# A change to a kernel

A Trainium2 kernel in Tile for eight cores. Each change is traced through the code before it is run; then its result is given, and at the end why.

## The reference

~~~python
import numpy as np
import jax
import jax.numpy as jnp
def _softmax(x, axis=-1):
    return jax.nn.softmax(x, axis=axis)
def _gelu(x):
    return jax.nn.gelu(x, approximate=True)
def _silu(x):
    return jax.nn.silu(x)
def _sigmoid(x):
    return jax.nn.sigmoid(x)
def _layernorm(x, axis=-1, eps=1e-05):
    m = jnp.mean(x, axis=axis, keepdims=True)
    v = jnp.var(x, axis=axis, keepdims=True)
    return (x - m) / jnp.sqrt(v + eps)
def _scatter_add(tgt, idx, src, axis=0):
    return tgt.at[idx].add(src)
def _segment_sum(src, seg, n):
    return jax.ops.segment_sum(src, seg, n)
kernel_name = 'mk_adaln_d1_jaxref_r8_9ac680'
def setup_float32(seed: int=0):
    np.random.seed(seed)
    _w = jnp.asarray
    def _L0_attn_setup():
        import jax, jax.numpy as jnp
        import numpy as np
        B, S, D = (1, 512, 128)
        H, W = (16, 64)
        HD = D // H
        key = jax.random.key(0)
        k1, k2, k3 = jax.random.split(key, 3)
        x = jax.random.normal(k1, (B, S, D), dtype=jnp.float32)
        w_qkv = jax.random.normal(k2, (D, 3 * D), dtype=jnp.float32) * 0.02
        w_out = jax.random.normal(k3, (D, D), dtype=jnp.float32) * 0.02
        return {'x': x, 'w_qkv': w_qkv, 'w_out': w_out}
    _L0_attn_in = _L0_attn_setup()
    def _L0_ffn_setup():
        import jax, jax.numpy as jnp
        import numpy as np
        DIM = 128
        HID = 352
        E = 8
        TOPK = 2
        B, S = (4, 128)
        key = jax.random.key(0)
        k_x, k_g, k1, k2, k3 = jax.random.split(key, 5)
        scale_d = 1.0 / np.sqrt(DIM)
        scale_h = 1.0 / np.sqrt(HID)
        return {'x': jax.random.normal(k_x, (B, S, DIM), dtype=jnp.float32), 'Wg': jax.random.normal(k_g, (E, DIM), dtype=jnp.float32) * scale_d, 'W1': jax.random.normal(k1, (E, HID, DIM), dtype=jnp.float32) * scale_d, 'W3': jax.random.normal(k3, (E, HID, DIM), dtype=jnp.float32) * scale_d, 'W2': jax.random.normal(k2, (E, DIM, HID), dtype=jnp.float32) * scale_h}
    _L0_ffn_in = _L0_ffn_setup()
    _L0_c = _w((lambda *s: np.random.randn(*s).astype(np.float32) * 0.05)(8, 128))
    _L0_wmod = _w((lambda *s: np.random.randn(*s).astype(np.float32) * 0.05)(128, 6 * 128) * 128 ** (-0.5))
    _d = {'L0_attn_x': _L0_attn_in['x'], 'L0_attn_w_qkv': _L0_attn_in['w_qkv'], 'L0_attn_w_out': _L0_attn_in['w_out'], 'L0_ffn_Wg': _L0_ffn_in['Wg'], 'L0_ffn_W1': _L0_ffn_in['W1'], 'L0_ffn_W3': _L0_ffn_in['W3'], 'L0_ffn_W2': _L0_ffn_in['W2'], 'L0_c': _L0_c, 'L0_wmod': _L0_wmod}
    _x0 = _d['L0_attn_x']
    _d['L0_attn_x'] = jax.random.normal(jax.random.fold_in(jax.random.key(0), 1), (8, 256, 128), dtype=_x0.dtype)
    del _x0
    return _d
def reference_float32(L0_attn_x, L0_attn_w_qkv, L0_attn_w_out, L0_ffn_Wg, L0_ffn_W1, L0_ffn_W3, L0_ffn_W2, L0_c, L0_wmod):
    def _L0_attn_ref(x, w_qkv, w_out):
        import jax, jax.numpy as jnp
        import numpy as np
        B, S, D = (1, 512, 128)
        H, W = (16, 64)
        HD = D // H
        b, s, d = x.shape
        qkv = x @ w_qkv
        q, k, v = jnp.split(qkv, 3, axis=-1)
        to_heads = lambda t: t.reshape(b, s, H, HD).transpose(0, 2, 1, 3)
        q, k, v = map(to_heads, (q, k, v))
        C = s // W
        qc = q.reshape(b, H, C, W, HD)
        kc = k.reshape(b, H, C, W, HD)
        vc = v.reshape(b, H, C, W, HD)
        zero = jnp.zeros_like(kc[:, :, :1])
        k_prev = jnp.concatenate([zero, kc[:, :, :-1]], axis=2)
        v_prev = jnp.concatenate([jnp.zeros_like(vc[:, :, :1]), vc[:, :, :-1]], axis=2)
        kcat = jnp.concatenate([k_prev, kc], axis=3)
        vcat = jnp.concatenate([v_prev, vc], axis=3)
        scores = jnp.einsum('bhcqd,bhckd->bhcqk', qc, kcat) / HD ** 0.5
        wq = jnp.arange(W)
        jk = jnp.arange(2 * W)
        ci = jnp.arange(C)
        causal = wq[:, None] + W >= jk[None, :]
        valid = ci[:, None, None] * W + jk[None, None, :] - W >= 0
        mask = causal[None] & valid
        scores = jnp.where(mask[None, None], scores, -jnp.inf)
        attn = jax.nn.softmax(scores, axis=-1)
        out = jnp.einsum('bhcqk,bhckd->bhcqd', attn, vcat)
        out = out.reshape(b, H, s, HD).transpose(0, 2, 1, 3).reshape(b, s, d)
        return out @ w_out
    def _L0_ffn_ref(x, Wg, W1, W3, W2):
        import jax, jax.numpy as jnp
        import numpy as np
        DIM = 128
        HID = 352
        E = 8
        TOPK = 2
        B, S = (4, 128)
        Bsz, Ssz, D = x.shape
        xt = x.reshape(Bsz * Ssz, D)
        scores = xt @ Wg.T
        top_vals, top_idx = jax.lax.top_k(scores, TOPK)
        weights = jax.nn.softmax(top_vals, axis=-1)
        h1 = jnp.einsum('td,ehd->teh', xt, W1)
        h3 = jnp.einsum('td,ehd->teh', xt, W3)
        expert_out = jnp.einsum('teh,edh->ted', jax.nn.silu(h1) * h3, W2)
        idx = top_idx[:, :, None]
        sel = jnp.take_along_axis(expert_out, idx, axis=1)
        out = jnp.sum(sel * weights[:, :, None], axis=1)
        return out.reshape(Bsz, Ssz, D)
    x = L0_attn_x
    mod = (_silu(L0_c) @ L0_wmod).reshape(L0_c.shape[0], 6, 1, -1)
    sa, ca, ga, sb, cb, gb = (mod[:, 0], mod[:, 1], mod[:, 2], mod[:, 3], mod[:, 4], mod[:, 5])
    ga = (2 * (ga >= 0) - 1) * jnp.maximum(jnp.abs(ga), 0.25)
    gb = (2 * (gb >= 0) - 1) * jnp.maximum(jnp.abs(gb), 0.25)
    h = _layernorm(x, axis=-1) * (1 + ca) + sa
    x = x + ga * _L0_attn_ref(h, L0_attn_w_qkv, L0_attn_w_out)
    h = _layernorm(x, axis=-1) * (1 + cb) + sb
    x = x + gb * _L0_ffn_ref(h, L0_ffn_Wg, L0_ffn_W1, L0_ffn_W3, L0_ffn_W2)
    return x
_drawn_inputs = setup_float32
def setup_float32(seed=0):
    import zlib
    import numpy as np
    out = dict(_drawn_inputs(seed))
    spreads = {}
    factors = {'L0_attn_w_qkv': 8.0, 'L0_attn_w_out': 8.0}
    for name, (base, spread) in spreads.items():
        noise = np.random.default_rng([zlib.crc32(name.encode()), seed]).standard_normal(out[name].shape)
        drawn = base * np.exp(spread * noise) if base else spread * noise
        out[name] = jnp.asarray(drawn.astype(out[name].dtype))
    for name, factor in factors.items():
        out[name] = (out[name] * factor).astype(out[name].dtype)
    return out
def setup_inputs():
    return {k: jnp.asarray(v).astype(jnp.bfloat16) for k, v in setup_float32(0).items()}
def reference(**inputs):
    out = reference_float32(**{k: v.astype(jnp.float32) for k, v in inputs.items()})
    return jax.tree.map(lambda v: v.astype(jnp.bfloat16), out)
~~~

## The kernel

This version passes the check below.

~~~python
import concourse.bass as bass
import concourse.tile as tile
from concourse import mybir
BF = mybir.dt.bfloat16
F32 = mybir.dt.float32
ALU = mybir.AluOpType
AF = mybir.ActivationFunctionType
ET = mybir.EngineType
SH = ("core_a", "core_b", "hbm")
NEG = -1e30
CH = (1, 2, 0)
ORDER = """
ex02 ex00 gps:D q1 ex01 sg m13:F ex03 m11:E vps:G m12:C sc1b xid:A ex12 ab ex13 m10:B sc1a ex10 gab gb
ex11 vm ws11 woutg at0:G rec0 wt20:F wl2A att0 fill1:D at1:E wl0A op0 ws10 lnd1 bn0 wgT rece1 ag0 ln0
att1 fill5:D op1 bc2 c1 c2 bc0 rs0 table xn0 bn1 fill1:D fm1:E fill1:D xp0:F fe fm2:E ag1 h20 fill2:D
rp0:F h1_00:G add1 mx0 h1_04:B h1_01:C pow1 th0 fi ge0 xn1 ab_0 si_00 h1_03:E wr0 xp1:H h21 si_04 IF
wp00:G si_01 wp01:F rp1:H xw00 h1_07:B mx1 ws20 xw01 ge1 h1_05:D si_03 h1_02:C si_05 ab_1 h3_00:G cp_00
th1 h3_01:E h1_09:F h3_03:D gt_01 h3_05:H h3_04:G si_07 y_01 cq_03 cp_04 h3_02:B ws21 wr1 si_02 si_09
gt_05 wp11:E dm_03 xw11 h1_10:D ws01 wp10:H h1_06:G ws00 y_03 h1_08:E xw10 pm_00 si_10 gt_02 h3_09:C
h3_10:F h3_07:D y_00 y_02 si_08 pm_04 gt_09 gt_10 si_06 cp_07 h3_06:E y_04 y_05 h1_11:F pm_07 h3_08:D
h3_11:C ob0 gt_06 gt_08 y_06 y_09 y_10 si_11 y_08 gt_11 y_07 y_11 ob1
""".split()
def input_shard_spec():
    return {
        "L0_attn_x": (SH, None, None),
        "L0_c": (SH, None),
        "L0_ffn_W1": (SH, None, None),
        "L0_ffn_W3": (SH, None, None),
        "L0_ffn_W2": (SH, None, None),
    }
def kernel(tc, ins, outs):
    with tc.sbuf_pool(name="sb", bufs=1) as sb, \
         tc.tile_pool(name="ps", bufs=1, space=bass.MemoryType.PSUM) as pp:
        with tc.manual_schedule(engines={ET.PE, ET.Activation, ET.DVE, ET.Pool}):
            emit(tc, sb, pp, ins, outs[0])
def emit(tc, sb, pp, ins, out_d):
    nc = tc.nc
    V, S, G, T = nc.vector, nc.scalar, nc.gpsimd, nc.tensor
    x_d, c_d, wmod_d = ins["L0_attn_x"], ins["L0_c"], ins["L0_wmod"]
    wqkv_d, wout_d, wg_d = ins["L0_attn_w_qkv"], ins["L0_attn_w_out"], ins["L0_ffn_Wg"]
    w1_d, w3_d, w2_d = ins["L0_ffn_W1"], ins["L0_ffn_W3"], ins["L0_ffn_W2"]
    GRP = [list(range(8))]
    held = [None]
    def bank(tag, name, dt=F32):
        if tag == "keep":
            return held[0]
        k = "ABCDEFGH".index(tag)
        b = big[:, 512 * k:512 * k + 512]
        return b if dt == F32 else b.bitcast(dt)
    def st(shape, dt, name):
        return sb.tile(shape, dt, name=name)
    big = pp.tile([128, 4096], F32, name="big")
    def flat(a):
        return a.rearrange("p a b -> p (a b)")
    S.preload_act_table_set("natural_log_exp_and_others")
    x = st([128, 2, 128], BF, "x")
    nc.sync.dma_start(out=x[:], in_=x_d[0].rearrange("(t p) d -> p t d", p=128))
    ccol = st([128, 1], BF, "ccol")
    nc.scalar.dma_start(out=ccol[:], in_=c_d[:, :].rearrange("o p -> p o"))
    wmod = st([128, 768], BF, "wmod")
    nc.sync.dma_start(out=wmod[:], in_=wmod_d[:, :])
    wqkv = st([128, 384], BF, "wqkv")
    nc.scalar.dma_start(out=wqkv[:], in_=wqkv_d[:, :])
    zb = st([128, 256], BF, "zb")
    V.memset(zb[:], 0.0)
    ident = st([128, 128], BF, "ident")
    V.memset(ident[:], 0.0)
    G.affine_select(out=ident[:], in_=ident[:], compare_op=ALU.not_equal, fill=1.0, base=0,
                    pattern=[[-1, 128]], channel_multiplier=1)
    mk = st([128, 2, 64], BF, "mk")
    V.memset(mk[:], 0.0)
    G.affine_select(out=mk[64:128], in_=mk[64:128], compare_op=ALU.is_ge, fill=NEG, base=0,
                    pattern=[[0, 2], [1, 64]], channel_multiplier=-1)
    mk0 = st([128, 2, 64], BF, "mk0")
    G.tensor_copy(out=mk0[:], in_=mk[:])
    G.memset(mk0[0:64, 0, :], NEG)
    w1r = st([128, 3, 128], BF, "w1r")
    w3r = st([128, 3, 128], BF, "w3r")
    w2r = st([128, 384], BF, "w2r")
    for wr_, wd in ((w1r, w1_d), (w3r, w3_d)):
        V.memset(wr_[96:128], 0.0)
        nc.sync.dma_start(out=wr_[0:117], in_=wd[0, 0:351].rearrange("(p c) d -> p c d", c=3))
    V.memset(w2r[:, 352:384], 0.0)
    nc.sync.dma_start(out=w2r[:, 0:352], in_=w2_d[0])
    for wr_, wd in ((w1r, w1_d), (w3r, w3_d)):
        nc.sync.dma_start(out=wr_[117:118, 0, :], in_=wd[0, 351:352])
    wout = st([128, 128], BF, "wout")
    nc.sync.dma_start(out=wout[:], in_=wout_d[:, :])
    wgr = st([8, 128], BF, "wgr")
    nc.sync.dma_start(out=wgr[:], in_=wg_d[:, :])
    eps = st([128, 1], F32, "eps")
    V.memset(eps[:], 1e-5)
    wqv = st([128, 4, 4, 32], BF, "wqv")
    V.memset(wqv[:], 0.0)
    hT = st([128, 320], BF, "hT")
    V.memset(hT[:, 0:64], 0.0)
    kT = st([128, 320], BF, "kT")
    V.memset(kT[:, 0:64], 0.0)
    om = st([128, 4, 32], BF, "om")
    V.memset(om[:], 0.0)
    for j in range(4):
        V.memset(om[:, j, 8 * j:8 * j + 8], 1.0)
    mhalf = st([128, 1], F32, "mhalf")
    V.memset(mhalf[:], -0.5)
    vm = st([128, 4, 4, 4, 32], BF, "vm")
    G.memset(vm[:, 0:2], 0.0)
    G.memset(vm[:, 2:4], 0.0)
    def fill(n, tag, w=256):
        junk = bank(tag, "junk")
        for _ in range(n):
            T.matmul(junk[:, 0:w], lhsT=zb[:, 0:128], rhs=zb[:, 0:w], start=True, stop=True)
    pt = st([128, 2, 4, 2, 4, 64], BF, "pt")
    B = {}
    def mask(p, g, tag=None, dst=None):
        m = mk0 if p == 0 else mk
        if dst is None:
            dst = B["sp", p, g] = bank(tag, "sp%d" % g)
        T.matmul(dst[:].rearrange("p (c j w) -> p c j w", c=2, j=4), lhsT=ident[:],
                 rhs=m[:].unsqueeze(2).to_broadcast([128, 2, 4, 64]), start=True, stop=False,
                 skip_group_check=True)
    fill(48, "C", 20)
    mask(0, 0, "A")
    mask(0, 1, "B")
    mask(0, 2, "C")
    mask(0, 3, "H")
    fill(2, "E", 64)
    st1 = st([128, 2, 6], F32, "st1")
    mv1 = st([128, 2, 2], F32, "mv1")
    xn1 = st([128, 2, 128], BF, "xn1")
    ec = st([128, 1], F32, "ec")
    e1 = st([128, 1], F32, "e1")
    er = st([128, 1], F32, "er")
    sc1 = st([128, 1], BF, "sc1")
    sc = st([128, 128], BF, "sc")
    l1 = st([128, 2], F32, "l1")
    r1 = st([128, 2], F32, "r1")
    S.activation(ec[:], ccol[:], AF.Exp, scale=-1.0)
    for t in range(2):
        V.bn_stats(out=st1[:, t, :], in_=x[:, t, :])
        if t == 1:
            V.reciprocal(out=er[:], in_=e1[:])
        V.bn_aggr(out=mv1[:, t, :], in_=st1[:, t, :])
        if t == 0:
            V.tensor_scalar(out=e1[:], in0=ec[:], scalar1=1.0, scalar2=None, op0=ALU.add)
        S.activation(l1[:, t:t + 1], mv1[:, t, 1:2], AF.Ln, bias=eps[:])
        S.activation(r1[:, t:t + 1], l1[:, t:t + 1], AF.Exp, scale=-0.5)
    mps = bank("F", "mps")
    mcol = st([128, 4], F32, "mcol")
    for t in range(2):
        if t == 0:
            V.tensor_tensor(out=sc1[:], in0=ccol[:], in1=er[:], op=ALU.mult)
        V.tensor_scalar(out=xn1[:, t, :], in0=x[:, t, :], scalar1=mv1[:, t, 0:1], scalar2=r1[:, t:t + 1],
                        op0=ALU.subtract, op1=ALU.mult)
    for k, j in enumerate((0, 3, 1, 4)):
        T.matmul(mps[:, k:k + 1], lhsT=wmod[:, 128 * j:128 * j + 128], rhs=sc1[:], start=True, stop=True)
    S.copy(mcol[:, 0:2], mps[:, 0:2])
    S.activation(mcol[:, 2:4], mps[:, 2:4], AF.Identity, bias=1.0)
    xt = [bank("G", "xt0", BF), bank("D", "xt1", BF)]
    for t in range(2):
        T.transpose(xt[t][:, 0:128], xn1[:, t, :], ident[:])
        fill(2, "E", 64)
    for t in range(2):
        V.tensor_scalar(out=hT[:, 64 + 128 * t:192 + 128 * t], in0=xt[t][:, 0:128], scalar1=mcol[:, 2:3],
                        scalar2=mcol[:, 0:1], op0=ALU.mult, op1=ALU.add)
    for j in range(4):
        G.tensor_copy(out=wqv[:, j, :, 8 * j:8 * j + 8],
                      in_=wqkv[:, 0:128].rearrange("p (g k) -> p g k", k=32)[:, :, 8 * j:8 * j + 8])
    G.tensor_tensor(out=sc[:], in0=ccol[:, 0:1].to_broadcast([128, 128]), in1=er[:, 0:1].to_broadcast([128, 128]),
                    op=ALU.mult)
    qv = [st([128, 4, 128], BF, "qv%d" % t) for t in range(2)]
    wloc = st([128, 3, 384], BF, "wloc")
    wall = st([128, 3, 8, 384], BF, "wall")
    wcast = tc.collective(replica_groups=GRP, shared_outs=[wall[:]], sems=3)
    cc = wcast.__enter__()
    def bcast(i):
        cc.remote_dma_broadcast_einops(wall[:, i], wloc[:, i], remote_sem=cc.sems[i], repeat="R p f -> S p R f")
        cc.wait_inc(cc.sems[i], 16, acquire=[wall[:, i]])
        if i == CH[-1]:
            wcast.__exit__(None, None, None)
    w2v = w2r[:].rearrange("p (k c) -> p c k", c=3)
    def wt(i, o):
        T.transpose(o[:, 0:128], w1r[:, i, :], ident[:])
        T.transpose(o[:, 128:256], w3r[:, i, :], ident[:])
        T.transpose(o[:, 256:384], w2v[:, i, :], ident[:])
    def kproj(t, kps):
        T.matmul(kps[:, 0:128], lhsT=wqkv[:, 128:256], rhs=hT[:, 64 + 128 * t:192 + 128 * t],
                 start=True, stop=True)
    def qproj(t, j, o):
        T.matmul(o, lhsT=wqv[:, j].rearrange("p g k -> p (g k)"), rhs=hT[:, 64 + 128 * t:192 + 128 * t],
                 start=True, stop=True)
    q0b = bank("G", "q0b")
    q0a = bank("F", "q0a")
    kps = bank("E", "kps")
    for j in range(2):
        qproj(0, j, q0a[:, 128 * j:128 * j + 128])
    kproj(0, kps[:, 0:128])
    for j in range(2):
        qproj(0, 2 + j, q0b[:, 128 * j:128 * j + 128])
    wtA = bank("D", "wtA", BF)
    wt(1, wtA[:, 0:384])
    V.tensor_copy(out=qv[0][:, 0:2, :], in_=q0a[:, 0:256].rearrange("p (j w) -> p j w", j=2))
    S.copy(kT[:, 64:192], kps[:, 0:128])
    kproj(1, kps[:, 128:256])
    S.copy(qv[0][:, 2:4, :], q0b[:, 0:256].rearrange("p (j w) -> p j w", j=2))
    V.tensor_copy(out=wloc[:, 1, :], in_=wtA[:, 0:384])
    S.copy(kT[:, 192:320], kps[:, 128:256])
    bcast(1)
    qv4 = [a[:].rearrange("p j (c w) -> p j c w", w=64) for a in qv]
    atT = st([128, 2, 128], BF, "atT")
    rec = st([128, 2, 128], F32, "rec")
    lnd = st([128, 2, 128], F32, "lnd")
    def scores(p, gs):
        for ci in range(2):
            c = 2 * p + ci
            for g in gs:
                r = slice(32 * g, 32 * g + 32)
                T.matmul(B["sp", p, g][:, 256 * ci:256 * ci + 256].rearrange("p (j w) -> p j w", j=4),
                         lhsT=kT[r, 64 * c:64 * c + 128], rhs=qv4[p][r, :, ci, :], start=False, stop=True,
                         skip_group_check=True)
    def exps(p, g):
        S.activation(pt[:, p, g].rearrange("p c j w -> p (c j w)"), B["sp", p, g][:], AF.Exp, scale=8.0 ** -0.5)
    def attend(p, tag):
        av = B["av", p] = bank(tag, "av")
        for j in range(4):
            for g in range(4):
                T.matmul(av[32 * g:32 * g + 32, 128:256].rearrange("p (c w) -> p c w", c=2), lhsT=om[:, j, :],
                         rhs=pt[:, p, g, :, j, :], start=(j == 0), stop=(j == 3), skip_group_check=True,
                         tile_position=(0, 32 * g))
        for ci in range(2):
            for j in range(4):
                for g in range(4):
                    T.matmul(av[32 * g:32 * g + 32, 64 * ci:64 * ci + 64], lhsT=vm[:, 2 * p + ci, j, g, :],
                             rhs=pt[:, p, g, ci, j, :], start=(j == 0), stop=(j == 3), skip_group_check=True,
                             tile_position=(0, 32 * g))
    def vproj(tag):
        vps = B["vps"] = bank(tag, "vps")
        for c in range(4):
            T.matmul(vps[:, 128 * c:128 * c + 128], lhsT=hT[:, 64 * c:64 * c + 128], rhs=wqkv[:, 256:384],
                     start=True, stop=True)
    def vmask(copy):
        vsrc = B["vps"][:].rearrange("p (c g k) -> p c g k", g=4, k=32)
        for j in range(4):
            copy(out=vm[:, :, j, :, 8 * j:8 * j + 8], in_=vsrc[:, :, :, 8 * j:8 * j + 8])
    def gproj(tag):
        gps = B["gps"] = bank(tag, "gps")
        T.matmul(gps[:, 0:128], lhsT=sc[:], rhs=wmod[:, 256:384], start=True, stop=True)
        T.matmul(gps[:, 128:256], lhsT=sc[:], rhs=wmod[:, 640:768], start=True, stop=True)
    def wtrans(tag):
        w = B["wt"] = bank(tag, "wt0", BF)
        wt(2, w[:, 0:384])
        wt(0, w[:, 384:768])
        T.transpose(w[:, 768:776], wgr[:], ident[0:8, 0:8])
    sg = st([128, 256], F32, "sg")
    ab = st([128, 256], F32, "ab")
    gab = st([128, 256], F32, "gab")
    gb = st([128, 128], BF, "gb")
    woutg = st([128, 128], BF, "woutg")
    wgT = st([128, 8], BF, "wgT")
    xn2 = st([128, 2, 128], BF, "xn2")
    h2T = st([128, 2, 128], BF, "h2T")
    xw = st([128, 2, 8, 128], BF, "xw")
    wps = st([128, 2, 2, 512], BF, "wps")
    sm = [st([128, 64], F32, "sm%d" % t) for t in range(2)]
    wr = st([128, 2, 8], BF, "wr")
    s1 = st([128, 12, 512], BF, "s1")
    gt = st([128, 12, 512], BF, "gt")
    h3s = st([128, 12, 512], BF, "h3s")
    w2g = st([128, 3, 8, 128], BF, "w2g")
    ob = st([128, 2, 128], BF, "ob")
    allo = [st([128, 8, 128], BF, "allo%d" % t) for t in range(2)]
    cf = st([128, 2, 2, 128], BF, "cf")
    one = st([128, 1], BF, "one")
    V.memset(one[:], 1.0)
    ff = st([128, 1], BF, "ff")
    fi = st([1, 1], mybir.dt.int32, "fi")
    def xid(tag):
        B["yb"] = B["yb"] if tag is None else bank(tag, "yb")
        T.matmul(B["yb"][:, 0:256], lhsT=ident[:], rhs=flat(x[:]), start=True, stop=False, skip_group_check=True)
    def Y(t):
        return B["yb"][:, 128 * t:128 * t + 128]
    scores(0, range(4))
    qps1 = bank("E", "qps1")
    for j in range(4):
        qproj(1, j, qps1[:, 128 * j:128 * j + 128])
    OP = {}
    RD = {}
    def add(name, fn, *rd):
        OP[name] = fn
        RD[name] = rd
    for p in range(2):
        for g in range(4):
            add("ex%d%d" % (p, g), lambda tag, p=p, g=g: exps(p, g), ("sp", p, g))
    for g in range(4):
        add("m1%d" % g, lambda tag, g=g: mask(1, g, tag))
    add("sc1a", lambda tag: scores(1, (0, 1)))
    add("sc1b", lambda tag: scores(1, (2, 3)))
    add("vps", vproj)
    add("gps", gproj)
    add("wt20", wtrans)
    add("q1", lambda tag: V.tensor_copy(out=qv[1][:], in_=qps1[:].rearrange("p (j w) -> p j w", j=4)))
    add("vm", lambda tag: vmask(V.tensor_copy), "vps")
    add("vmA", lambda tag: vmask(lambda out, in_: S.copy(out, in_)), "vps")
    add("sg", lambda tag: V.tensor_scalar(out=sg[:], in0=B["gps"][:, 0:256], scalar1=0.0, scalar2=0.5, op0=ALU.is_ge,
                                          op1=ALU.subtract), "gps")
    add("ab", lambda tag: V.tensor_tensor(out=ab[:], in0=B["gps"][:, 0:256], in1=sg[:], op=ALU.mult), "gps")
    add("gab", lambda tag: V.scalar_tensor_tensor(out=gab[:], in0=ab[:], scalar=0.125, in1=sg[:], op0=ALU.max,
                                                  op1=ALU.mult))
    add("woutg", lambda tag: V.scalar_tensor_tensor(out=woutg[:], in0=wout[:], scalar=4.0, in1=gab[:, 0:128],
                                                    op0=ALU.mult, op1=ALU.mult))
    add("gb", lambda tag: G.tensor_scalar(out=gb[:], in0=gab[:, 128:256], scalar1=4.0, scalar2=None, op0=ALU.mult))
    for c, o in ((2, 0), (0, 384)):
        add("wl%d" % c, lambda tag, c=c, o=o: V.tensor_copy(out=wloc[:, c, :], in_=B["wt"][:, o:o + 384]), "wt")
        add("wl%dA" % c, lambda tag, c=c, o=o: S.copy(wloc[:, c, :], B["wt"][:, o:o + 384]), "wt")
        add("bc%d" % c, lambda tag, c=c: bcast(c))
    add("wgT", lambda tag: V.tensor_scalar(out=wgT[:], in0=B["wt"][:, 768:776], scalar1=0.5, scalar2=None,
                                           op0=ALU.mult), "wt")
    add("xid", xid)
    add("table", lambda tag: S.preload_act_table_set("silu_and_others"))
    def h2_act(t):
        S.activation(h2T[:, t, :], B["xp", t][:, 0:128], AF.Identity, scale=mcol[:, 3:4], bias=mcol[:, 1:2])
    def xpose(t, tag):
        xp = B["xp", t] = bank(tag, "xp", BF)
        T.transpose(xp[:, 0:128], xn2[:, t, :], ident[:])
    def rproj(t, tag):
        rp = B["rp", t] = bank(tag, "rp")
        T.matmul(rp[:, 0:8], lhsT=h2T[:, t, :], rhs=wgT[:], start=True, stop=True)
    def wbc(t, i, tag):
        wp = bank(tag, "wp")
        B["wp", t, i] = wp
        for k in range(4):
            T.matmul(wp[:, 128 * k:128 * k + 128], lhsT=wr[:, t, 4 * i + k:4 * i + k + 1].to_broadcast([128, 128]),
                     rhs=ident[:], start=True, stop=True)
    def weigh(t, i, src):
        V.tensor_tensor(out=xw[:, t, 4 * i:4 * i + 4, :], in0=src.rearrange("p (e t) -> p e t", e=4),
                        in1=h2T[:, t, :].unsqueeze(1).to_broadcast([128, 4, 128]), op=ALU.mult)
    for t in range(2):
        def tile_ops(t, s, T_):
            add("at" + T_, lambda tag: attend(t, tag))
            add("rec" + T_, lambda tag: V.reciprocal(out=rec[:, t, :], in_=B["av", t][:, 128:256]), ("av", t))
            add("lnd" + T_, lambda tag: S.activation(lnd[:, t, :], B["av", t][:, 128:256], AF.Ln), ("av", t))
            add("rece" + T_, lambda tag: S.activation(rec[:, t, :], lnd[:, t, :], AF.Exp, scale=-1.0))
            add("att" + T_, lambda tag: V.tensor_tensor(out=atT[:, t, :], in0=B["av", t][:, 0:128], in1=rec[:, t, :],
                                                        op=ALU.mult), ("av", t))
            add("op" + T_, lambda tag: T.matmul(Y(t), lhsT=atT[:, t, :], rhs=woutg[:], start=False, stop=True,
                                                skip_group_check=True))
            add("bn" + T_, lambda tag: V.bn_stats(out=s[:, 0:6], in_=Y(t)))
            add("ag" + T_, lambda tag: V.bn_aggr(out=s[:, 8:10], in_=s[:, 0:6]))
            add("ln" + T_, lambda tag: S.activation(s[:, 10:11], s[:, 9:10], AF.Ln, bias=eps[:]))
            add("rs" + T_, lambda tag: S.activation(s[:, 11:12], s[:, 10:11], AF.Exp, scale=-0.5))
            add("add" + T_, lambda tag: G.tensor_tensor(out=s[:, 10:11], in0=s[:, 9:10], in1=eps[:], op=ALU.add))
            add("pow" + T_, lambda tag: G.tensor_tensor(out=s[:, 11:12], in0=s[:, 10:11], in1=mhalf[:], op=ALU.pow))
            add("xn" + T_, lambda tag: V.tensor_scalar(out=xn2[:, t, :], in0=Y(t), scalar1=s[:, 8:9],
                                                       scalar2=s[:, 11:12], op0=ALU.subtract, op1=ALU.mult))
            add("xp" + T_, lambda tag: xpose(t, tag))
            add("h2" + T_, lambda tag: V.tensor_scalar(out=h2T[:, t, :], in0=B["xp", t][:, 0:128],
                                                       scalar1=mcol[:, 3:4], scalar2=mcol[:, 1:2], op0=ALU.mult,
                                                       op1=ALU.add), ("xp", t))
            add("h2" + T_ + "A", lambda tag: h2_act(t), ("xp", t))
            add("rp" + T_, lambda tag: rproj(t, tag))
            add("mx" + T_, lambda tag: V.max(out=s[:, 16:24], in_=B["rp", t][:, 0:8]), ("rp", t))
            add("th" + T_, lambda tag: S.activation(s[:, 24:25], s[:, 17:18], AF.Tanh, scale=-1.0, bias=s[:, 16:17]))
            add("ge" + T_, lambda tag: V.tensor_scalar(out=s[:, 40:48], in0=B["rp", t][:, 0:8], scalar1=s[:, 17:18],
                                                       scalar2=0.5, op0=ALU.is_ge, op1=ALU.mult), ("rp", t))
            add("ab_" + T_, lambda tag: V.scalar_tensor_tensor(out=s[:, 32:40], in0=B["rp", t][:, 0:8],
                                                               scalar=s[:, 16:17], in1=s[:, 40:48], op0=ALU.is_ge,
                                                               op1=ALU.subtract), ("rp", t))
            add("wr" + T_, lambda tag: V.scalar_tensor_tensor(out=wr[:, t, :], in0=s[:, 32:40], scalar=s[:, 24:25],
                                                              in1=s[:, 40:48], op0=ALU.mult, op1=ALU.add))
            for i in range(2):
                n = T_ + str(i)
                b = ("wp", t, i)
                add("wp" + n, lambda tag, i=i: wbc(t, i, tag))
                add("xw" + n, lambda tag, i=i, b=b: weigh(t, i, B[b][:]), b)
                add("xc" + n, lambda tag, i=i, b=b: S.copy(wps[:, t, i], B[b][:]), b)
                add("xm" + n, lambda tag, i=i: weigh(t, i, wps[:, t, i]))
            add("ob" + T_, lambda tag: (S.copy(ob[:, t, :], Y(t)), store(t)))
            add("ob" + T_ + "D", lambda tag: (V.tensor_copy(out=ob[:, t, :], in_=Y(t)), store(t)))
        tile_ops(t, sm[t], str(t))
    def store(t):
        with tc.collective(replica_groups=GRP, shared_outs=[allo[t][:]], sems=1) as cc:
            cc.remote_dma_broadcast_einops(flat(allo[t][:]), ob[:, t, :], remote_sem=cc.sems[0],
                                           repeat="R (a b) f -> S (R a) (b f)", sizes={"a": 16, "b": 8})
            cc.wait_inc(cc.sems[0], 16, acquire=[allo[t][:]])
        nc.sync.dma_start(out=out_d[:, 128 * t:128 * t + 128, :].rearrange("r (a b) d -> r a (b d)", a=16),
                          in_=flat(allo[t][:]))
    def scale_w2(i, hf):
        G.tensor_tensor(out=w2g[:, i, 4 * hf:4 * hf + 4], in0=wall[:, i, 4 * hf:4 * hf + 4, 256:384],
                        in1=gb[:].unsqueeze(1).to_broadcast([128, 4, 128]), op=ALU.mult)
    def h1_mm(k, t, hf, i, tag):
        h = bank(tag, "h1") if tag else B["h1", k]
        B["h1", k] = h
        for e in range(4):
            T.matmul(h[:, 128 * e:128 * e + 128], lhsT=wall[:, i, 4 * hf + e, 0:128], rhs=h2T[:, t, :],
                     start=True, stop=True)
    def h3_mm(k, t, hf, i, tag):
        h = bank(tag, "h3") if tag else B["h3", k]
        B["h3", k] = h
        for e in range(4):
            T.matmul(h[:, 128 * e:128 * e + 128], lhsT=wall[:, i, 4 * hf + e, 128:256], rhs=xw[:, t, 4 * hf + e, :],
                     start=True, stop=True)
    def y_mm(k, t, hf, i):
        for e in range(4):
            T.matmul(Y(t), lhsT=gt[:, k, 128 * e:128 * e + 128], rhs=w2g[:, i, 4 * hf + e, :], start=False, stop=True,
                     skip_group_check=True)
    for hf in range(2):
        for i in CH:
            add("ws%d%d" % (i, hf), lambda tag, i=i, hf=hf: scale_w2(i, hf))
    for k in range(12):
        def unit(k, t, hf, i):
            K = "_%02d" % k
            add("h1" + K, lambda tag: h1_mm(k, t, hf, i, tag))
            add("si" + K, lambda tag: S.activation(s1[:, k], B["h1", k][:], AF.Silu), ("h1", k))
            add("h3" + K, lambda tag: h3_mm(k, t, hf, i, tag))
            add("gt" + K, lambda tag: V.tensor_tensor(out=gt[:, k], in0=B["h3", k][:], in1=s1[:, k], op=ALU.mult),
                ("h3", k))
            for n in ("cp", "cq"):
                add(n + K, lambda tag: S.copy(h3s[:, k], B["h3", k][:]), ("h3", k))
            add("pm" + K, lambda tag: G.tensor_tensor(out=gt[:, k], in0=h3s[:, k], in1=s1[:, k], op=ALU.mult))
            add("dm" + K, lambda tag: V.tensor_tensor(out=gt[:, k], in0=h3s[:, k], in1=s1[:, k], op=ALU.mult))
            add("y" + K, lambda tag: y_mm(k, t, hf, i))
        unit(k, k // 6, k % 6 // 3, CH[k % 3])
    add("c1", lambda tag: V.tensor_scalar(out=cf[:, 0], in0=rec[:], scalar1=2.0 ** -60, scalar2=None, op0=ALU.is_ge))
    add("c2", lambda tag: V.tensor_scalar(out=cf[:, 1], in0=rec[:], scalar1=2.0 ** 60, scalar2=None, op0=ALU.is_le))
    add("c1P", lambda tag: G.tensor_scalar(out=cf[:, 0], in0=rec[:], scalar1=2.0 ** -60, scalar2=None, op0=ALU.is_ge))
    add("c2P", lambda tag: G.tensor_scalar(out=cf[:, 1], in0=rec[:], scalar1=2.0 ** 60, scalar2=None, op0=ALU.is_le))
    def count1(tag):
        b = B["fc"] = bank(tag, "fc")
        for k in range(4):
            T.matmul(b[:, 0:1], lhsT=cf[:, k // 2, k % 2, :], rhs=one[:], start=(k == 0), stop=(k == 3))
    def count2(tag):
        b = B["fd"] = bank(tag, "fd")
        T.matmul(b[0:1, 0:1], lhsT=ff[:], rhs=one[:], start=True, stop=True)
    add("fm1", count1)
    add("fe", lambda tag: V.tensor_scalar(out=ff[:], in0=B["fc"][:, 0:1], scalar1=512.0, scalar2=None,
                                          op0=ALU.is_equal), "fc")
    add("fm2", count2)
    add("fi", lambda tag: V.tensor_copy(out=fi[:], in_=B["fd"][0:1, 0:1]), "fd")
    am = st([128, 192], BF, "am")
    mq = st([128, 2, 192], F32, "mq")
    sq = st([128, 2, 2, 192], F32, "sq")
    mx = st([128, 2, 16], F32, "mx")
    nmd = st([128, 2, 512], BF, "nmd")
    om4 = st([128, 4, 4, 32], BF, "om4")
    ones = st([128, 128], BF, "ones")
    def safe_setup(tag):
        V.memset(am[:], 0.0)
        V.tensor_copy(out=am[:, 0:64], in_=mk[:, 0, :])
        V.memset(am[0:64, 64:128], NEG)
        V.memset(am[64:128, 128:192], NEG)
        b = bank(tag, "qk")
        T.matmul(b[:, 0:128], lhsT=am[:, 0:128], rhs=ident[:], start=True, stop=True)
        T.matmul(b[0:64, 128:192], lhsT=am[64:128, 128:192], rhs=ident[64:128, 64:128], start=True, stop=True)
        T.matmul(b[64:128, 128:192], lhsT=mk[64:128, 1, :], rhs=ident[64:128, 64:128], start=True, stop=True)
        for p in range(2):
            V.tensor_copy(out=mq[:, p, :], in_=b[:, 0:192])
        V.memset(mq[:, 0, 0:64], NEG)
        V.memset(ones[:], 1.0)
        V.tensor_copy(out=om4[:], in_=om[:].unsqueeze(2).to_broadcast([128, 4, 4, 32]))
    def safe_softmax(p, tags):
        for k in range(8):
            q = bank(tags[k % 2], "qm")
            for i in range(2):
                g, j = k // 2, 2 * (k % 2) + i
                r = slice(32 * g, 32 * g + 32)
                T.matmul(q[:, 192 * i:192 * i + 192], lhsT=qv[p][r, j, :], rhs=kT[r, 128 * p:128 * p + 192],
                         start=True, stop=True)
            V.tensor_tensor(out=sq[:, k % 2], in0=q[:, 0:384].rearrange("p (i k) -> p i k", i=2),
                            in1=mq[:, p:p + 1, :].to_broadcast([128, 2, 192]), op=ALU.add)
            V.tensor_reduce(out=mx[:, 0, 2 * k:2 * k + 2], in_=sq[:, k % 2], axis=mybir.AxisListType.X, op=ALU.max)
        V.tensor_scalar(out=mx[:, 1, :], in0=mx[:, 0, :], scalar1=-1.0, scalar2=None, op0=ALU.mult)
        for g in range(4):
            nd = nmd[:, g % 2].rearrange("p (c j w) -> p c j w", c=2, j=4)
            V.tensor_tensor(out=nd, in0=ident[:].rearrange("p (c w) -> p c w", c=2).unsqueeze(2)
                            .to_broadcast([128, 2, 4, 64]),
                            in1=mx[:, 1, 4 * g:4 * g + 4].unsqueeze(1).unsqueeze(3).to_broadcast([128, 2, 4, 64]),
                            op=ALU.mult)
            mask(p, g, tags[g % 2])
            scores(p, (g,))
            T.matmul(B["sp", p, g][:], lhsT=ones[:], rhs=nmd[:, g % 2], start=False, stop=True, skip_group_check=True)
            exps(p, g)
        den, num = bank(tags[0], "den"), bank(tags[1], "num")
        for j in range(4):
            T.matmul(den[:].rearrange("p (g c w) -> p g c w", g=4, c=2), lhsT=om4[:, j].rearrange("p g k -> p (g k)"),
                     rhs=pt[:, p, :, :, j, :], start=(j == 0), stop=(j == 3), skip_group_check=True)
        for ci in range(2):
            for j in range(4):
                T.matmul(num[:, 256 * ci:256 * ci + 256].rearrange("p (g w) -> p g w", g=4),
                         lhsT=vm[:, 2 * p + ci, j].rearrange("p g k -> p (g k)"), rhs=pt[:, p, :, ci, j, :],
                         start=(j == 0), stop=(j == 3), skip_group_check=True)
        for g in range(4):
            r = slice(32 * g, 32 * g + 32)
            V.reciprocal(out=rec[r, p, :], in_=den[r, 128 * g:128 * g + 128])
            V.tensor_tensor(out=atT[r, p, :].rearrange("p (c w) -> p c w", c=2),
                            in0=num[r, :].rearrange("p (c g w) -> p c g w", c=2, g=4)[:, :, g, :],
                            in1=rec[r, p, :].rearrange("p (c w) -> p c w", c=2), op=ALU.mult)
    BANKOP = {"xp0": ("xp", 0), "xp1": ("xp", 1), "rp0": ("rp", 0), "rp1": ("rp", 1)}
    for k in range(12):
        BANKOP["h1_%02d" % k] = ("h1", k)
        BANKOP["h3_%02d" % k] = ("h3", k)
    for k in range(4):
        BANKOP["wp%d%d" % (k // 2, k % 2)] = ("wp", k // 2, k % 2)
    def guard(done, todo, owner):
        flag = nc.values_load(fi[0:1, 0:1], engines=[ET.PE, ET.Activation, ET.DVE],
                              skip_runtime_bounds_check_because="only compared")
        late = {b for n in todo for b in RD.get(n, ())} | {"yb"}
        live = {tag for tag, b in owner.items() if b in late}
        free = [tag for tag in "ABCDEFGH" if tag not in live]
        first = ["op0", "op1", "bn0", "bn1", "ag0", "ag1", "ln0", "rs0", "ln1", "rs1", "table"]
        again = [n for n in done if n[:2] in ("xn", "xp", "h2", "rp", "mx", "th", "ge", "wr", "wp", "xw", "xc", "xm",
                                              "h1", "si", "h3", "gt", "cp", "cq", "pm", "dm", "y_") or n[:3] == "ab_"]
        assert "xn0" in done and "xn1" in done and "table" in done
        with tc.If(flag != 128):
            S.preload_act_table_set("natural_log_exp_and_others")
            safe_setup(free[0])
            for p in range(2):
                safe_softmax(p, free[:2])
            xid(None)
            for n in first:
                OP[n](None)
            k = 0
            for n in again:
                n = n.replace("pm_", "dm_")
                if n not in BANKOP:
                    OP[n](None)
                elif BANKOP[n] in late:
                    REDO[n](None)
                else:
                    OP[n](free[k % len(free)])
                    k += 1
    def redo_of(name, b):
        def run(tag):
            keep = B[b]
            save = held[0]
            held[0] = keep
            OP[name]("keep")
            held[0] = save
        return run
    REDO = {n: redo_of(n, b) for n, b in BANKOP.items()}
    names = [o.split(":")[0] for o in ORDER]
    owner = {}
    KEY = {"vps": "vps", "gps": "gps", "wt20": "wt", "xid": "yb", "fm1": "fc", "fm2": "fd", "at0": ("av", 0),
           "at1": ("av", 1)}
    KEY.update(BANKOP)
    for n, o in enumerate(ORDER):
        name, _, tag = o.partition(":")
        if name == "IF":
            guard(names[:n], names[n + 1:], owner)
        elif name.startswith("fill"):
            fill(int(name[4:]), tag)
        else:
            OP[name](tag or None)
            if tag:
                owner[tag] = KEY.get(name, name)
~~~

## The check

Each version is built for the chip and then run in the instruction-level simulator with its race detector on. The run must end, and the outputs must be finite and agree with the reference within bounds. A version can fail by a data race, a semaphore race, a deadlock, NaN or inf, wrong values, a read of memory that it has not written, or a refusal by the build. The simulator fills memory that was never written with NaN and refuses most reads of bytes that still belong to an earlier tile. Tile gives a tile its slot at its first write; tiles of one tag take their slots in the order in which the code first writes them, while other ready work may be reordered; a deadlock over slots is found when the kernel is built.

## Change 1, to the kernel above

~~~diff
--- before.py
+++ after.py
@@ -10,15 +10,15 @@
 NEG = -1e30
 CH = (1, 2, 0)
 ORDER = """
-ex02 ex00 gps:D q1 ex01 sg m13:F ex03 m11:E vps:G m12:C sc1b xid:A ex12 ab ex13 m10:B sc1a ex10 gab gb
-ex11 vm ws11 woutg at0:G rec0 wt20:F wl2A att0 fill1:D at1:E wl0A op0 ws10 lnd1 bn0 wgT rece1 ag0 ln0
-att1 fill5:D op1 bc2 c1 c2 bc0 rs0 table xn0 bn1 fill1:D fm1:E fill1:D xp0:F fe fm2:E ag1 h20 fill2:D
-rp0:F h1_00:G add1 mx0 h1_04:B h1_01:C pow1 th0 fi ge0 xn1 ab_0 si_00 h1_03:E wr0 xp1:H h21 si_04 IF
-wp00:G si_01 wp01:F rp1:H xw00 h1_07:B mx1 ws20 xw01 ge1 h1_05:D si_03 h1_02:C si_05 ab_1 h3_00:G cp_00
-th1 h3_01:E h1_09:F h3_03:D gt_01 h3_05:H h3_04:G si_07 y_01 cq_03 cp_04 h3_02:B ws21 wr1 si_02 si_09
-gt_05 wp11:E dm_03 xw11 h1_10:D ws01 wp10:H h1_06:G ws00 y_03 h1_08:E xw10 pm_00 si_10 gt_02 h3_09:C
-h3_10:F h3_07:D y_00 y_02 si_08 pm_04 gt_09 gt_10 si_06 cp_07 h3_06:E y_04 y_05 h1_11:F pm_07 h3_08:D
-h3_11:C ob0 gt_06 gt_08 y_06 y_09 y_10 si_11 y_08 gt_11 y_07 y_11 ob1
+gps:H ex0a q1 wt20:G vps:F sg m1a:A ex0b wl2 sc1a ab bc2 vmA wgT ex1a ad0:C wl0 bc0 gab m1b:D sc1b an0:F
+gb rec0 woutg ex1b att0 xid:C fill1:H op0 bn0 ws10 ws11 ag0 ln0 ad1:D rs0 an1:E rec1 xn0 fill6:H xp0:D
+att1 op1 c2 c1P h20 bn1 fm1:E rp0:D ag1 mx0 h1_00:F table th0 add1 h1_04:A fe ge0 fm2:E ab_0 pow1 si_00
+h1_02:B wr0 h1_01:G wp00:D si_02 fi ws00 wp01:E xn1 xp1:B ws20 si_01 h1_03:F xw00 h21A h1_05:H h3_01:D
+h3_02:B xw01 si_04 h1_11:G gt_01 rp1:E mx1 si_03 ge1 h3_03:A h3_05:F ab_1 cp_02 h1_10:D h3_04:B ws21
+si_11 th1 h1_08:E h3_00:G gt_03 pm_02 y_01 y_03 wr1 wp11:A cq_05 h1_09:F gt_04 gt_00 si_08 si_05 y_04
+xw11 si_10 wp10:H IF fill1:E y_02 h3_09:A si_09 ws01 y_00 h3_10:F dm_05 xw10 y_05 gt_10 h3_11:D h1_07:H
+cp_09 ob0 h3_08:A si_07 gt_11 pm_09 h1_06:F gt_08 h3_06:G h3_07:D gt_07 si_06 y_11 y_09 cq_06 y_08 y_10
+y_07 dm_06 y_06 ob1
 """.split()
 def input_shard_spec():
     return {
@@ -122,7 +122,7 @@
     mask(0, 0, "A")
     mask(0, 1, "B")
     mask(0, 2, "C")
-    mask(0, 3, "H")
+    mask(0, 3, "D")
     fill(2, "E", 64)
     st1 = st([128, 2, 6], F32, "st1")
     mv1 = st([128, 2, 2], F32, "mv1")
@@ -155,7 +155,7 @@
         T.matmul(mps[:, k:k + 1], lhsT=wmod[:, 128 * j:128 * j + 128], rhs=sc1[:], start=True, stop=True)
     S.copy(mcol[:, 0:2], mps[:, 0:2])
     S.activation(mcol[:, 2:4], mps[:, 2:4], AF.Identity, bias=1.0)
-    xt = [bank("G", "xt0", BF), bank("D", "xt1", BF)]
+    xt = [bank("G", "xt0", BF), bank("H", "xt1", BF)]
     for t in range(2):
         T.transpose(xt[t][:, 0:128], xn1[:, t, :], ident[:])
         fill(2, "E", 64)
@@ -196,7 +196,7 @@
     kproj(0, kps[:, 0:128])
     for j in range(2):
         qproj(0, 2 + j, q0b[:, 128 * j:128 * j + 128])
-    wtA = bank("D", "wtA", BF)
+    wtA = bank("H", "wtA", BF)
     wt(1, wtA[:, 0:384])
     V.tensor_copy(out=qv[0][:, 0:2, :], in_=q0a[:, 0:256].rearrange("p (j w) -> p j w", j=2))
     S.copy(kT[:, 64:192], kps[:, 0:128])
@@ -217,21 +217,32 @@
                 T.matmul(B["sp", p, g][:, 256 * ci:256 * ci + 256].rearrange("p (j w) -> p j w", j=4),
                          lhsT=kT[r, 64 * c:64 * c + 128], rhs=qv4[p][r, :, ci, :], start=False, stop=True,
                          skip_group_check=True)
-    def exps(p, g):
-        S.activation(pt[:, p, g].rearrange("p c j w -> p (c j w)"), B["sp", p, g][:], AF.Exp, scale=8.0 ** -0.5)
-    def attend(p, tag):
-        av = B["av", p] = bank(tag, "av")
+    def exps(p, g, n, b):
+        S.activation(pt[:, p, g:g + n].rearrange("p g c j w -> p (g c j w)"), b, AF.Exp, scale=8.0 ** -0.5)
+    def exp_pair(p, g, n):
+        k = TAG[p, g]
+        exps(p, g, n, big[:, 512 * k:512 * (k + n)])
+    def den(p, tag):
+        d = B["dn", p] = bank(tag, "den")
         for j in range(4):
             for g in range(4):
-                T.matmul(av[32 * g:32 * g + 32, 128:256].rearrange("p (c w) -> p c w", c=2), lhsT=om[:, j, :],
+                T.matmul(d[32 * g:32 * g + 32, 0:128].rearrange("p (c w) -> p c w", c=2), lhsT=om[:, j, :],
                          rhs=pt[:, p, g, :, j, :], start=(j == 0), stop=(j == 3), skip_group_check=True,
                          tile_position=(0, 32 * g))
+    def num(p, tag):
+        n = B["nm", p] = bank(tag, "num")
         for ci in range(2):
             for j in range(4):
                 for g in range(4):
-                    T.matmul(av[32 * g:32 * g + 32, 64 * ci:64 * ci + 64], lhsT=vm[:, 2 * p + ci, j, g, :],
+                    T.matmul(n[32 * g:32 * g + 32, 64 * ci:64 * ci + 64], lhsT=vm[:, 2 * p + ci, j, g, :],
                              rhs=pt[:, p, g, ci, j, :], start=(j == 0), stop=(j == 3), skip_group_check=True,
                              tile_position=(0, 32 * g))
+    TAG = {(0, 0): 0, (0, 2): 2}
+    def mask_pair(g, tag):
+        k = "ABCDEFGH".index(tag)
+        TAG[1, g] = k
+        mask(1, g, tag)
+        mask(1, g + 1, "ABCDEFGH"[k + 1])
     def vproj(tag):
         vps = B["vps"] = bank(tag, "vps")
         for c in range(4):
@@ -273,11 +284,22 @@
     V.memset(one[:], 1.0)
     ff = st([128, 1], BF, "ff")
     fi = st([1, 1], mybir.dt.int32, "fi")
-    def xid(tag):
-        B["yb"] = B["yb"] if tag is None else bank(tag, "yb")
-        T.matmul(B["yb"][:, 0:256], lhsT=ident[:], rhs=flat(x[:]), start=True, stop=False, skip_group_check=True)
+    def xid(t, tag):
+        B["y", t] = bank(tag, "y") if tag else B["y", t]
+        T.matmul(Y(t), lhsT=ident[:], rhs=x[:, t, :], start=True, stop=False, skip_group_check=True)
+    def xid2(tag):
+        b = bank(tag, "y")
+        B["y", 0], B["y", 1] = b[:, 0:128], b[:, 128:256]
+        T.matmul(b[:, 0:256], lhsT=ident[:], rhs=flat(x[:]), start=True, stop=False, skip_group_check=True)
     def Y(t):
-        return B["yb"][:, 128 * t:128 * t + 128]
+        return B["y", t][:, 0:128]
+    scores(0, range(4))
+    qps1 = bank("E", "qps1")
+    for j in range(4):
+        qproj(1, j, qps1[:, 128 * j:128 * j + 128])
+    qps1 = bank("E", "qps1")
+    for j in range(4):
+        qproj(1, j, qps1[:, 128 * j:128 * j + 128])
     scores(0, range(4))
     qps1 = bank("E", "qps1")
     for j in range(4):
@@ -287,11 +309,12 @@
     def add(name, fn, *rd):
         OP[name] = fn
         RD[name] = rd
+    add("ex0", lambda tag: exp_pair(0, 0, 4))
     for p in range(2):
-        for g in range(4):
-            add("ex%d%d" % (p, g), lambda tag, p=p, g=g: exps(p, g), ("sp", p, g))
-    for g in range(4):
-        add("m1%d" % g, lambda tag, g=g: mask(1, g, tag))
+        add("ex%da" % p, lambda tag, p=p: exp_pair(p, 0, 2))
+        add("ex%db" % p, lambda tag, p=p: exp_pair(p, 2, 2))
+    add("m1a", lambda tag: mask_pair(0, tag))
+    add("m1b", lambda tag: mask_pair(2, tag))
     add("sc1a", lambda tag: scores(1, (0, 1)))
     add("sc1b", lambda tag: scores(1, (2, 3)))
     add("vps", vproj)
@@ -314,7 +337,9 @@
         add("bc%d" % c, lambda tag, c=c: bcast(c))
     add("wgT", lambda tag: V.tensor_scalar(out=wgT[:], in0=B["wt"][:, 768:776], scalar1=0.5, scalar2=None,
                                            op0=ALU.mult), "wt")
-    add("xid", xid)
+    add("xid", xid2)
+    for t in range(2):
+        add("xid%d" % t, lambda tag, t=t: xid(t, tag))
     add("table", lambda tag: S.preload_act_table_set("silu_and_others"))
     def h2_act(t):
         S.activation(h2T[:, t, :], B["xp", t][:, 0:128], AF.Identity, scale=mcol[:, 3:4], bias=mcol[:, 1:2])
@@ -335,12 +360,13 @@
                         in1=h2T[:, t, :].unsqueeze(1).to_broadcast([128, 4, 128]), op=ALU.mult)
     for t in range(2):
         def tile_ops(t, s, T_):
-            add("at" + T_, lambda tag: attend(t, tag))
-            add("rec" + T_, lambda tag: V.reciprocal(out=rec[:, t, :], in_=B["av", t][:, 128:256]), ("av", t))
-            add("lnd" + T_, lambda tag: S.activation(lnd[:, t, :], B["av", t][:, 128:256], AF.Ln), ("av", t))
+            add("ad" + T_, lambda tag: den(t, tag))
+            add("an" + T_, lambda tag: num(t, tag))
+            add("rec" + T_, lambda tag: V.reciprocal(out=rec[:, t, :], in_=B["dn", t][:, 0:128]), ("dn", t))
+            add("lnd" + T_, lambda tag: S.activation(lnd[:, t, :], B["dn", t][:, 0:128], AF.Ln), ("dn", t))
             add("rece" + T_, lambda tag: S.activation(rec[:, t, :], lnd[:, t, :], AF.Exp, scale=-1.0))
-            add("att" + T_, lambda tag: V.tensor_tensor(out=atT[:, t, :], in0=B["av", t][:, 0:128], in1=rec[:, t, :],
-                                                        op=ALU.mult), ("av", t))
+            add("att" + T_, lambda tag: V.tensor_tensor(out=atT[:, t, :], in0=B["nm", t][:, 0:128], in1=rec[:, t, :],
+                                                        op=ALU.mult), ("nm", t))
             add("op" + T_, lambda tag: T.matmul(Y(t), lhsT=atT[:, t, :], rhs=woutg[:], start=False, stop=True,
                                                 skip_group_check=True))
             add("bn" + T_, lambda tag: V.bn_stats(out=s[:, 0:6], in_=Y(t)))
@@ -477,21 +503,21 @@
             mask(p, g, tags[g % 2])
             scores(p, (g,))
             T.matmul(B["sp", p, g][:], lhsT=ones[:], rhs=nmd[:, g % 2], start=False, stop=True, skip_group_check=True)
-            exps(p, g)
-        den, num = bank(tags[0], "den"), bank(tags[1], "num")
+            exps(p, g, 1, B["sp", p, g][:])
+        dn, nm = bank(tags[0], "den"), bank(tags[1], "num")
         for j in range(4):
-            T.matmul(den[:].rearrange("p (g c w) -> p g c w", g=4, c=2), lhsT=om4[:, j].rearrange("p g k -> p (g k)"),
+            T.matmul(dn[:].rearrange("p (g c w) -> p g c w", g=4, c=2), lhsT=om4[:, j].rearrange("p g k -> p (g k)"),
                      rhs=pt[:, p, :, :, j, :], start=(j == 0), stop=(j == 3), skip_group_check=True)
         for ci in range(2):
             for j in range(4):
-                T.matmul(num[:, 256 * ci:256 * ci + 256].rearrange("p (g w) -> p g w", g=4),
+                T.matmul(nm[:, 256 * ci:256 * ci + 256].rearrange("p (g w) -> p g w", g=4),
                          lhsT=vm[:, 2 * p + ci, j].rearrange("p g k -> p (g k)"), rhs=pt[:, p, :, ci, j, :],
                          start=(j == 0), stop=(j == 3), skip_group_check=True)
         for g in range(4):
             r = slice(32 * g, 32 * g + 32)
-            V.reciprocal(out=rec[r, p, :], in_=den[r, 128 * g:128 * g + 128])
+            V.reciprocal(out=rec[r, p, :], in_=dn[r, 128 * g:128 * g + 128])
             V.tensor_tensor(out=atT[r, p, :].rearrange("p (c w) -> p c w", c=2),
-                            in0=num[r, :].rearrange("p (c g w) -> p c g w", c=2, g=4)[:, :, g, :],
+                            in0=nm[r, :].rearrange("p (c g w) -> p c g w", c=2, g=4)[:, :, g, :],
                             in1=rec[r, p, :].rearrange("p (c w) -> p c w", c=2), op=ALU.mult)
     BANKOP = {"xp0": ("xp", 0), "xp1": ("xp", 1), "rp0": ("rp", 0), "rp1": ("rp", 1)}
     for k in range(12):
@@ -502,19 +528,20 @@
     def guard(done, todo, owner):
         flag = nc.values_load(fi[0:1, 0:1], engines=[ET.PE, ET.Activation, ET.DVE],
                               skip_runtime_bounds_check_because="only compared")
-        late = {b for n in todo for b in RD.get(n, ())} | {"yb"}
+        late = {b for n in todo for b in RD.get(n, ())} | {"y0", "y1", "yb"}
         live = {tag for tag, b in owner.items() if b in late}
         free = [tag for tag in "ABCDEFGH" if tag not in live]
         first = ["op0", "op1", "bn0", "bn1", "ag0", "ag1", "ln0", "rs0", "ln1", "rs1", "table"]
         again = [n for n in done if n[:2] in ("xn", "xp", "h2", "rp", "mx", "th", "ge", "wr", "wp", "xw", "xc", "xm",
                                               "h1", "si", "h3", "gt", "cp", "cq", "pm", "dm", "y_") or n[:3] == "ab_"]
         assert "xn0" in done and "xn1" in done and "table" in done
-        with tc.If(flag != 128):
+        with tc.If(flag != 129):
             S.preload_act_table_set("natural_log_exp_and_others")
             safe_setup(free[0])
             for p in range(2):
                 safe_softmax(p, free[:2])
-            xid(None)
+            for t in range(2):
+                xid(t, None)
             for n in first:
                 OP[n](None)
             k = 0
@@ -538,8 +565,7 @@
     REDO = {n: redo_of(n, b) for n, b in BANKOP.items()}
     names = [o.split(":")[0] for o in ORDER]
     owner = {}
-    KEY = {"vps": "vps", "gps": "gps", "wt20": "wt", "xid": "yb", "fm1": "fc", "fm2": "fd", "at0": ("av", 0),
-           "at1": ("av", 1)}
+    KEY = {"vps": "vps", "gps": "gps", "wt20": "wt", "xid": "yb", "xid0": "y0", "xid1": "y1", "fm1": "fc", "fm2": "fd"}
     KEY.update(BANKOP)
     for n, o in enumerate(ORDER):
         name, _, tag = o.partition(":")
@@ -551,3 +577,5 @@
             OP[name](tag or None)
             if tag:
                 owner[tag] = KEY.get(name, name)
+                if name in ("m1a", "m1b"):
+                    owner["ABCDEFGH"["ABCDEFGH".index(tag) + 1]] = name
~~~

### Trace

1. The diff, in order.
- `ORDER` is rewritten: new banks, the paired exps `ex0a`/`ex0b`/`ex1a`/`ex1b`, split `ad`/`an`, `IF` moved later.
- `mask(0, 3, "H")` becomes bank D; `xt1` and `wtA` move from D to H.
- `exps` takes a count and a source; `exp_pair` reads two adjacent banks; `attend` splits into `den` and `num`; `TAG` and `mask_pair` are new.
- `xid` becomes one-tile, with a new `xid2`; `Y(t)` reads `B["y", t]`.
- `scores(0, range(4))` and the `qps1` block gain extra copies.
- OP entries follow: `ex0`, `m1a`, `m1b`, `xid0/1`, `ad`, `an`, with `rec`/`lnd`/`att` reading `dn`/`nm`.
- `safe_softmax` renames its locals to `dn`, `nm`.
- `guard`: `late` gains `y0`, `y1`; the compare becomes `flag != 129`; the single `xid(None)` becomes a loop of `xid(t, None)`.
- `KEY` and `owner` bookkeeping follow.

2. Early banks. p=0 masks go to A, B, C, D. `xt` uses G and H, `mps` F, the junk fills C and E. `wtA` in H follows the `hT` reads of `xt1`. `gps:H` then follows the `wloc[:, 1, :]` copy of `wtA`. `wt20:G` follows the read of `q0b`, `vps:F` the read of `q0a`. Tile orders these reuses by the tracked accesses to `big`, so no hazard is visible here.

3. Paired exps. `ex0a` gives k=0, `big[:, 0:1024]`, banks A and B, into `pt[:, 0, 0:2]`, 2·2·4·64 = 1024 elements. `ex0b` gives k=2, C and D. `m1a:A` writes masks into A and B after `ex0a`, with `TAG[1,0]=0`. `m1b:D` writes D and E after `ex0b` and `q1`, with `TAG[1,2]=3`. Shapes agree, and each `TAG` entry exists before its reader: `TAG[1,0]` before `ex1a`, `TAG[1,2]` before `ex1b`.

4. Doubled scores. Is p=0 accumulated twice? `scores` issues `start=False` onto the banks that `mask` opened with `start=True`. The new text holds two calls of `scores(0, range(4))` before `ex0a` is issued. The PSUM page of the Trainium skill says that a matmul without the first flag adds where the bit is set, so the banks hold mask + 2·scores. The fast-path softmax of tile 0 therefore uses doubled logits. The extra `qps1` blocks use `start=True` and only repeat the same result. Whether the doubled logits reach the output depends on the guard.

5. The guard value. `ff` is 1 where the count equals 512, and `count2` sums 128 partitions, so `fi` is at most 128. `flag != 129` is always true, and the body always runs. `safe_softmax` reopens each score bank with `mask(p, g, ...)`, issues `scores` once, and rewrites `pt`, `rec` and `atT` for both p. Step 4's error is thus overwritten in `atT`. What matters now is whether the recovery rebuilds the rest.

6. Recovery of the residual bank. `ORDER` has `xid:C`, which calls `xid2`: `B["y", 0] = b[:, 0:128]` and `B["y", 1] = b[:, 128:256]`, both in bank C. One matmul with `start=True` covers both in the fast path. In the guard the loop issues:
- t=0: `T.matmul(Y(0), lhsT=ident[:], rhs=x[:, 0, :], start=True, stop=False, ...)`: the bits of bank C are cleared, columns 0..127 are written, their bits set.
- t=1: the same into `Y(1)`, columns 128..255, with `start=True`. Does this disturb columns 0..127? The PSUM page states that the first-flag matmul clears bits over the whole 2 KiB bank on the written quadrants. So columns 0..127 keep x, with clear bits; columns 128..255 have set bits.
- Next `op0`: `T.matmul(Y(0), lhsT=atT[:, 0, :], rhs=woutg[:], start=False, ...)`. With clear bits this overwrites: `Y(0)` becomes the gated attention alone, without x. `op1` finds set bits and adds properly.
No matmul sits between the loop and `op0`, since `first` begins `"op0", "op1"`. TensorE matmuls complete in program order, so no schedule restores the bits.

7. Consequence. `bn0`, `ag0`, `rs0` and the replayed `xn0` normalise a residual lacking x, so routing and experts for tile 0 are computed from a wrong input. `ob0` copies `Y(0)` to the output without the O(1) residual. The first 128 tokens of every core are far from the reference. The numbers stay finite: variance plus `eps` goes through Ln and Exp, and no division by zero appears.

8. Replay banks. At `IF` the owners are A `wp11`, B `h3_04`, C `yb`, D `h1_10`, E `h1_08`, F `h1_09`, G `h3_00`, H `wp10`. The todo list reads `("h1", 9)` through `si_09` and `("wp", 1, 0)` through `xw10`, so live is C, F, H and free is A, B, D, E, G. Replay counts: `xp0` 0, `rp0` 1, `h1_00` 2, `h1_04` 3 (E), `h1_02` 4 (G), `h1_01` 5 (A), `wp00` 6 (B), `wp01` 7 (D), `xp1` 8 (E). Is `h1_04` consumed before `xp1` retakes E? In `ORDER`, `xp1:B` precedes `si_04`. So the replayed `si_04` reads E after the transpose has overwritten its first 64 words. Tile orders the accesses, so this is stale content rather than a race, and a second source of wrong values.

9. Is the body refused or hung? `values_load` names PE, Activation and DVE. Replayed `pm_` names become `dm_`, so Pool work is avoided. `dm_02` reads `h3s[:, 2]`, written by the replayed `cp_02`. `xid(t, None)` finds `B["y", t]` set by `xid2`. `"xn0"`, `"xn1"` and `"table"` stand before `IF`, so the assertion holds. `first` uses `ln1` and `rs1`, which are registered. Nothing here stops the build.

10. Remaining changed places. `den` and `num` run one group per quadrant at a time: for each g the j=0 matmul opens it and no other first-flag matmul in that quadrant falls before j=3; `num` finishes ci=0 before ci=1 begins. `ad0:C` precedes `xid:C`, and `rec0` has read it. `an0:F` follows `vmA`; `an1:E` follows `ex1b`. The Pool op `c1P` has SBUF operands only. The fast-path exp of doubled logits should stay in fp32 range: scores after the 8^-0.5 scale have a spread of a few units, so doubled tails remain below about 88.

11. Weighing. Race, deadlock and refusal find no supporting line. Two faults give finite wrong numbers; the certain and first one is the second `start=True` in bank C, executed on every run because 128 never equals 129. The doubled scores alone would be hidden by the replay. The forecast is an output mismatch, largest in tokens 0..127 of each core.

Verdict before the run: it gives wrong values (chance of passing: 4 in 100).

### Result

The version gave wrong values.

~~~text
AssertionError: relative error 6.403648e-01 > 2e-2
assert 0.640364765239146 < 0.02
~~~

## Trying a fix

Relative error 0.64 against 0.02 follows from steps 5 and 6: `129` always runs the replay, whose second `start=True` drops x from `Y(0)`. Steps 4 and 8 add doubled `scores` and the clobbered `h1_04`; all four places are mended.

~~~diff
--- before.py
+++ after.py
@@ -289,16 +289,9 @@
         T.matmul(Y(t), lhsT=ident[:], rhs=x[:, t, :], start=True, stop=False, skip_group_check=True)
     def xid2(tag):
-        b = bank(tag, "y")
+        b = B["yb"] = bank(tag, "y") if tag else B["yb"]
         B["y", 0], B["y", 1] = b[:, 0:128], b[:, 128:256]
         T.matmul(b[:, 0:256], lhsT=ident[:], rhs=flat(x[:]), start=True, stop=False, skip_group_check=True)
     def Y(t):
         return B["y", t][:, 0:128]
-    scores(0, range(4))
-    qps1 = bank("E", "qps1")
-    for j in range(4):
-        qproj(1, j, qps1[:, 128 * j:128 * j + 128])
-    qps1 = bank("E", "qps1")
-    for j in range(4):
-        qproj(1, j, qps1[:, 128 * j:128 * j + 128])
     scores(0, range(4))
     qps1 = bank("E", "qps1")
@@ -536,14 +529,14 @@
                                               "h1", "si", "h3", "gt", "cp", "cq", "pm", "dm", "y_") or n[:3] == "ab_"]
         assert "xn0" in done and "xn1" in done and "table" in done
-        with tc.If(flag != 129):
+        with tc.If(flag != 128):
             S.preload_act_table_set("natural_log_exp_and_others")
             safe_setup(free[0])
             for p in range(2):
                 safe_softmax(p, free[:2])
-            for t in range(2):
-                xid(t, None)
+            for n in ("xid", "xid0", "xid1"):
+                if n in done:
+                    OP[n](None)
             for n in first:
                 OP[n](None)
-            k = 0
             for n in again:
                 n = n.replace("pm_", "dm_")
@@ -553,6 +546,5 @@
                     REDO[n](None)
                 else:
-                    OP[n](free[k % len(free)])
-                    k += 1
+                    OP[n](home[n])
     def redo_of(name, b):
         def run(tag):
@@ -566,4 +558,5 @@
     names = [o.split(":")[0] for o in ORDER]
     owner = {}
+    home = dict(o.split(":") for o in ORDER if ":" in o)
     KEY = {"vps": "vps", "gps": "gps", "wt20": "wt", "xid": "yb", "xid0": "y0", "xid1": "y1", "fm1": "fc", "fm2": "fd"}
     KEY.update(BANKOP)
~~~

Scores are added once, a healthy count of 128 skips the body, and recovery reopens bank C with one matmul. Replayed operations take the banks named in `ORDER`, so their lifetimes match the fast path; none of them uses C. The main risk is the ordinary path, which the always-run replay hid: its exps span two banks and its reuses are tight. Each reader was found before its bank's next writer. Chance of passing: 88 in 100.

The patched version passed the check.

The pass fits a sound ordinary path; whether `fi` reached 128 is not shown, so the recovery edits stay unproven, nor was this run on a chip. By the code the patch cures all four places and adds no order. It gives up `129`, which forced recovery. The cause lets step 4 "add doubled `scores`" to the error; `safe_softmax` had already replaced their results. `home[n]` has no check against a live bank that is never replayed, such as `yb`; this `ORDER` needs none.

## Why change 1 failed

The PSUM page of the Trainium skill decides the case: a first-flag matmul clears the bits of the whole bank in every quadrant it writes, whichever columns it names, and a later matmul without the flag overwrites where the bit is clear.

Before the change, one 256-column `xid` matmul opened both halves together, in the fast path and in recovery alike, and a healthy count skipped recovery.

A chip follows the same bit rule and would be harmed.

The trace in hindsight. Steps 5 and 6 hold and decided it. Recounted: the free banks are A, B, D, E, G, and `h1_04` at k=3 and `xp1` at k=8 both give E. Step 8 names one collision of several. Others are `wp01` (k=7) and `h3_02` (k=12) in D before `xw01`, `h1_03` (k=9) and `rp1` (k=14) in G before `si_03`, and `h1_05` (k=10) and `h3_03` (k=15) in A before `si_05`. In the patched version each replayed operation takes its own bank again, which removes them all. The first result settles that the build accepts the branch and that the values stay finite; it does not separate steps 6 and 8. Step 10's bound on doubled tails was an estimate. Step 2 leaned on Tile ordering bank reuse, which the pass fits.

To carry over. When a change forces or splits a rarely taken recovery branch, trace its PSUM first-flag matmuls per bank and its bank recycling against each later reader; a run that never takes the branch says nothing about it.
